# Block-quantised gated feed-forward and causal attention layer with residual additions

A Trainium2 kernel in raw Bass, and a series of changes to it. Each change is traced through the code, then its result is given.

The kernel keeps 8192 rows in `xs` as 64 tiles of 128 and works on them in stages, each an `nc.Block()` with one instruction stream per engine. A first stage quantises the feed-forward weights in blocks of 16 and transposes all weights; `feed_forward` then pipelines tiles through the vector, Pool, tensor and scalar engines, and `project_qkv` splits q and k into three bf16 parts stored to DRAM. `attention` handles 32 groups of four heads, finds row maxima two groups ahead of the scores, and shares `misc_ps` between transposed maxima and transposed outputs. Counting semaphores order the work inside a stage: a wait names the count that must have been reached, and parity slots or a ring of four let neighbouring chunks and groups overlap.

## The inputs

The reference program's inputs, by name, type and shape:

~~~text
L0_attn_x: float32 [8, 1024, 256]
L0_attn_Wq: float32 [256, 256]
L0_attn_Wk: float32 [256, 256]
L0_attn_Wv: float32 [256, 256]
L0_attn_Wo: float32 [256, 256]
L0_ffn_w_gate: float32 [704, 256]
L0_ffn_w_up: float32 [704, 256]
L0_ffn_w_down: float32 [256, 704]
~~~

## The kernel

This version passes the check below. Parts that the changes do not touch are left out, as marked.

~~~python
import numpy as np
import concourse.bass as bass
from concourse import mybir
from contextlib import ExitStack
F32 = mybir.dt.float32
BF16 = mybir.dt.bfloat16
U32 = mybir.dt.uint32
ALU = mybir.AluOpType
ACT = mybir.ActivationFunctionType
AX = mybir.AxisListType
P = 128
BATCH, SEQ, DIM = 8, 1024, 256
HIDDEN = 704
HEADS, DH = 16, 16
ROWS = BATCH * SEQ
TILES = ROWS // P
SEQ_TILES = SEQ // P
KD = DIM // P
KH = -(-HIDDEN // P)
LAST_H = HIDDEN - (KH - 1) * P
BLK = 16
NB_D, NB_H = DIM // BLK, HIDDEN // BLK
EPS = 1e-5
CHUNK = 512
HALF_H = HIDDEN // 2
EXPONENT_BITS = 0x7F800000
HALF_MANTISSA = 0x00400000
MAGIC_SCALE = float(2 ** 22)
MAGIC_FLOOR = 1.5 * MAGIC_SCALE
TIE_DOWN = 1.0 + 2.0 ** -22
SCALE_MIN = 1e-12
GROUP = 4
GROUPS = HEADS // GROUP
STACK = 6 * DH
STACK_MAX = STACK + 2
VPAD = 32
RING = 4
MASKED = -1.0e30
def flat(ap):
    return ap.rearrange("p o c -> p (o c)")
def blocks(ap):
    return ap.rearrange("p (b i) -> p b i", i=BLK)
def spread(ap, n=BLK):
    return ap.unsqueeze(2).broadcast_to([ap.shape[0], ap.shape[1], n])
def build(nc, x_in, wq_in, wk_in, wv_in, wo_in, wg_in, wu_in, wd_in, y_out):
    V, S, G, T = nc.vector, nc.scalar, nc.gpsimd, nc.tensor
    top = ExitStack()
    with top:
        def sem(name):
            return top.enter_context(nc.semaphore(name))
        def sb(ctx, name, shape, dt):
            return ctx.enter_context(nc.sbuf_tensor(name, shape, dt))
        bank = [top.enter_context(nc.psum_tensor(f"bank{i}", [P, CHUNK], F32)) for i in range(4)]
        wide = [top.enter_context(nc.psum_tensor(f"wide{i}", [P, 2, CHUNK], F32)) for i in range(2)]
# ... lines 55 to 65 left out
        qk_parts = [nc.dram_tensor(f"{n}_parts", [3, DIM, ROWS], BF16, kind="Internal").ap() for n in "qk"]
        v_pad = nc.dram_tensor("v_pad", [TILES, P, HEADS, VPAD], F32, kind="Internal").ap()
        max_rows = nc.dram_tensor("max_rows", [BATCH * GROUPS, 2, GROUP * SEQ], BF16, kind="Internal").ap()
        attn_rows = nc.dram_tensor("attn_rows", [ROWS, DIM], F32, kind="Internal").ap()
# ... lines 70 to 72 left out
        with ExitStack() as ctx:
# ... lines 74 to 76 left out
            WN = KH * DIM
# ... lines 78 to 102 left out
            W_BANKS = 4
            with nc.Block() as block:
                @block.sync
                def _(sp):
                    sp.wait_ge(zeroed, 1)
                    for w, src in enumerate((wg_in, wu_in)):
                        full = (KH - 1) * P
                        sp.dma_start(raw[w][:, 0:KH - 1, :],
                                     src[0:full, :].rearrange("(n p) k -> p n k", p=P)).then_inc(w_loaded[w], 16)
                        sp.dma_start(raw[w][0:LAST_H, KH - 1, :], src[full:HIDDEN, :]).then_inc(w_loaded[w], 16)
                    sp.dma_start(raw[2][:, :, :], wd_in.rearrange("(o p) n -> p o n", p=P)).then_inc(w_loaded[2], 16)
                    for w, src in enumerate((wq_in, wk_in, wv_in, wo_in)):
                        sp.dma_start(raw_qkvo[:, w, :, :],
                                     src.rearrange("(o p) k -> p o k", p=P)).then_inc(w_loaded[3], 16)
                    for b in range(BATCH):
                        t = slice(b * SEQ_TILES, (b + 1) * SEQ_TILES)
                        sp.dma_start(xs[:, t, :], x_view[:, t, :]).then_inc(x_loaded[b], 16)
                @block.gpsimd
                def _(pool):
                    G.memset(ident[:], 0.0).then_inc(consts, 1)
                    G.memset(mask_qk[:], 0.0).then_inc(consts, 1)
                    G.memset(mask_kq[:], 0.0).then_inc(consts, 1)
                    G.memset(relu_bias[:], -MAGIC_FLOOR).then_inc(consts, 1)
                    G.memset(minus_half[:], -0.5).then_inc(consts, 1)
                    G.memset(eps_tile[:], EPS).then_inc(consts, 1)
                    pool.wait_ge(consts, 6)
                    G.affine_select(out=ident[:], in_=ident[:], compare_op=ALU.not_equal, fill=1.0, base=0,
                                    pattern=[[-1, P]], channel_multiplier=1).then_inc(consts, 1)
                    G.affine_select(out=mask_qk[:], in_=mask_qk[:], compare_op=ALU.is_ge, fill=MASKED, base=0,
                                    pattern=[[-1, P]], channel_multiplier=1).then_inc(consts, 1)
                    G.affine_select(out=mask_kq[:], in_=mask_kq[:], compare_op=ALU.is_ge, fill=MASKED, base=0,
                                    pattern=[[1, P]], channel_multiplier=-1).then_inc(consts, 1)
                    pool.wait_ge(consts, 7)
                    G.tensor_copy(ident_bf[:], ident[:]).then_inc(consts, 1)
                @block.vector
                def _(dve):
# ... lines 139 to 141 left out
                    for w in range(3):
                        n = WN if w < 2 else KD * HIDDEN
                        nb = n // BLK
                        wr = raw[w][:, :, :].rearrange("p a b -> p (a b)")
                        dve.wait_ge(w_loaded[w], 32 if w < 2 else 16)
                        V.tensor_reduce(amax[:, :nb], blocks(wr), AX.X, ALU.max,
                                        apply_absolute_value=True).then_inc(w_step, 1)
                        dve.wait_ge(w_step, step + 1)
                        V.tensor_scalar(neg_scale[:, :nb], amax[:, :nb], -1.0 / 6.0, -SCALE_MIN, ALU.mult, ALU.min)
# ... lines 151 to 154 left out
                        dve.wait_ge(w_step, step + 3)
                        V.tensor_tensor(blocks(vv[:, :n]), blocks(wr), spread(rec[:, :nb]), ALU.mult).then_inc(w_step, 1)
                        dve.wait_ge(w_step, step + 4)
                        V.tensor_scalar(mm[:, :n].bitcast(U32), vv[:, :n].bitcast(U32), EXPONENT_BITS, HALF_MANTISSA,
                                        ALU.bitwise_and, ALU.bitwise_or).then_inc(w_step, 1)
                        dve.wait_ge(w_step, step + 5)
                        V.tensor_scalar(mm[:, :n], mm[:, :n], 1.5, MAGIC_SCALE, ALU.max, ALU.mult).then_inc(w_step, 1)
                        dve.wait_ge(w_step, step + 6)
                        V.tensor_tensor(uu[:, :n], mm[:, :n], vv[:, :n], ALU.add).then_inc(w_step, 1)
                        dve.wait_ge(w_step, step + 7)
                        V.tensor_tensor(vv[:, :n], mm[:, :n], uu[:, :n], ALU.subtract).then_inc(w_step, 1)
                        dve.wait_ge(w_step, step + 8)
                        V.tensor_tensor(blocks(wr), blocks(vv[:, :n]), spread(neg_scale[:, :nb]),
                                        ALU.mult).then_inc(w_ready, 1)
                        step += 8
                @block.tensor
                def _(pe):
                    pe.wait_ge(consts, 10)
                    for n, (w, src, _, _, _) in enumerate(turns):
                        if w < 3:
                            pe.wait_ge(w_ready, w + 1)
                        else:
                            pe.wait_ge(w_loaded[3], 64)
                        q, slot = divmod(n, 4)
                        if slot == 0 and q >= W_BANKS:
                            pe.wait_ge(w_ev, 4 * (q - W_BANKS + 1))
                        rows, cols = src.shape[0], src.shape[1]
                        T.transpose(bank[q % W_BANKS][0:cols, slot * P:slot * P + rows], src,
                                    ident[0:rows, 0:rows]).then_inc(w_tp, 1)
                @block.scalar
                def _(act):
                    for n, (_, src, dst, cols, rows) in enumerate(turns):
                        q, slot = divmod(n, 4)
                        act.wait_ge(w_tp, min(4 * (q + 1), len(turns)))
                        S.copy(dst, bank[q % W_BANKS][0:cols, slot * P:slot * P + rows]).then_inc(w_ev, 1)
        names = ("stats aggr eps rstd z amax_z nscale_z dscale_z rec_z v_z exp_z magic_z u_z g_z xq xT xT_sb "
# ... lines 191 to 193 left out
        def feed_forward(phase, store):
            base = phase * TILES
            s = ffn_sem
            with ExitStack() as ctx:
# ... lines 198 to 216 left out
                def x_tile(i):
                    return flat(xs[:, bass.ds(i, 1), :])
                def ok(i):
                    return not isinstance(i, int) or 0 <= i < TILES
                def done(eng, name, i):
                    if isinstance(i, int) and base + i < 0:
                        return
                    eng.wait_ge(s[name], i + (base + 1))
                def steps(eng, step):
                    first, last = 2, TILES - 2
                    for i in range(-2, first):
                        step(i, i % 2)
                    with eng.Fori(0, (last - first) // 2) as it:
                        for par in range(2):
                            step(it * 2 + (first + par), par)
                    for i in range(last, TILES + 2):
                        step(i, i % 2)
                with nc.Block() as block:
                    @block.vector
                    def _(dve):
# ... lines 237 to 239 left out
                        def step(i, par):
                            back, front, out = ok(i), ok(i + 2), ok(i - 2)
                            if back:
                                done(dve, "silu", i)
                                done(dve, "gate_up", i)
                                V.tensor_tensor(h[:].rearrange("p (a b) -> p a b", a=2),
                                                silu[:, par, :].rearrange("p (a b) -> p a b", a=2),
                                                up_ps[:, :, 0:HALF_H], ALU.mult).then_inc(s["h"], 1)
                            if out:
                                done(dve, "down", i - 2)
                                V.scalar_tensor_tensor(out=x_tile(i - 2), in0=down_ps[:, 0:DIM], scalar=0.5,
                                                       in1=x_tile(i - 2), op0=ALU.mult,
                                                       op1=ALU.add).then_inc(s["resid"], 1)
                            if front:
                                V.bn_stats(stats[:], x_tile(i + 2)).then_inc(s["stats"], 1)
                            if front:
                                done(dve, "stats", i + 2)
                            if back:
                                done(dve, "h", i)
                                V.tensor_reduce(amax_h[:], blocks(h[:]), AX.X, ALU.max,
                                                apply_absolute_value=True).then_inc(s["amax_h"], 1)
                            if front:
                                V.bn_aggr(aggr[:], stats[:]).then_inc(s["aggr"], 1)
                            if back:
                                done(dve, "amax_h", i)
                                done(dve, "hq", i - 2)
                                V.tensor_scalar(dscale_h[:], amax_h[:], TIE_DOWN / 6.0, SCALE_MIN * TIE_DOWN,
                                                ALU.mult, ALU.max).then_inc(s["dscale_h"], 1)
                                V.tensor_scalar(nscale_h[:, par, :], amax_h[:], -1.0 / 6.0, -SCALE_MIN,
                                                ALU.mult, ALU.min).then_inc(s["nscale_h"], 1)
                                done(dve, "dscale_h", i)
                                V.reciprocal(rec_h[:], dscale_h[:]).then_inc(s["rec_h"], 1)
                                done(dve, "rec_h", i)
                                V.tensor_tensor(blocks(v_h[:]), blocks(h[:]), spread(rec_h[:]),
                                                ALU.mult).then_inc(s["v_h"], 1)
                            if front:
                                done(dve, "rstd", i + 2)
                                V.tensor_scalar(z[:], x_tile(i + 2), aggr[:, 0:1], rstd[:], ALU.subtract,
                                                ALU.mult).then_inc(s["z"], 1)
                            if back:
                                done(dve, "v_h", i)
# ... lines 281 to 283 left out
                            if front:
                                done(dve, "z", i + 2)
                                V.tensor_reduce(amax_z[:], blocks(z[:]), AX.X, ALU.max,
                                                apply_absolute_value=True).then_inc(s["amax_z"], 1)
                                done(dve, "amax_z", i + 2)
                                done(dve, "xq", i)
                                V.tensor_scalar(dscale_z[:], amax_z[:], TIE_DOWN / 6.0, SCALE_MIN * TIE_DOWN,
                                                ALU.mult, ALU.max).then_inc(s["dscale_z"], 1)
                                V.tensor_scalar(nscale_z[:, par, :], amax_z[:], -1.0 / 6.0, -SCALE_MIN,
                                                ALU.mult, ALU.min).then_inc(s["nscale_z"], 1)
                                done(dve, "dscale_z", i + 2)
                                V.reciprocal(rec_z[:], dscale_z[:]).then_inc(s["rec_z"], 1)
                            if back:
                                done(dve, "magic_h", i)
                                V.scalar_tensor_tensor(out=u_h[:], in0=magic_h[:], scalar=MAGIC_FLOOR, in1=v_h[:],
                                                       op0=ALU.add, op1=ALU.add).then_inc(s["u_h"], 1)
                            if front:
                                done(dve, "rec_z", i + 2)
                                V.tensor_tensor(blocks(v_z[:]), blocks(z[:]), spread(rec_z[:]),
                                                ALU.mult).then_inc(s["v_z"], 1)
                                done(dve, "v_z", i + 2)
                                V.tensor_scalar(exp_z[:].bitcast(U32), v_z[:].bitcast(U32), EXPONENT_BITS,
                                                HALF_MANTISSA, ALU.bitwise_and,
                                                ALU.bitwise_or).then_inc(s["exp_z"], 1)
                            if back:
                                done(dve, "u_h", i)
                                done(dve, "hq", i - 1)
                                V.scalar_tensor_tensor(out=g_h[:], in0=magic_h[:], scalar=MAGIC_FLOOR, in1=u_h[:],
                                                       op0=ALU.add, op1=ALU.subtract).then_inc(s["g_h"], 1)
                            if front:
                                done(dve, "magic_z", i + 2)
                                V.scalar_tensor_tensor(out=u_z[:], in0=magic_z[:], scalar=MAGIC_FLOOR, in1=v_z[:],
                                                       op0=ALU.add, op1=ALU.add).then_inc(s["u_z"], 1)
                                done(dve, "u_z", i + 2)
                                done(dve, "xq", i + 1)
                                V.scalar_tensor_tensor(out=g_z[:], in0=magic_z[:], scalar=MAGIC_FLOOR, in1=u_z[:],
                                                       op0=ALU.add, op1=ALU.subtract).then_inc(s["g_z"], 1)
                        steps(dve, step)
                    @block.gpsimd
                    def _(pool):
                        def step(i, par):
                            if ok(i + 2):
                                done(pool, "aggr", i + 2)
                                G.tensor_tensor(eps_var[:], aggr[:, 1:2], eps_tile[:, 0:1],
                                                ALU.add).then_inc(s["eps"], 1)
                                done(pool, "eps", i + 2)
                                done(pool, "z", i + 1)
                                G.tensor_tensor(rstd[:], eps_var[:], minus_half[:, 0:1],
                                                ALU.pow).then_inc(s["rstd"], 1)
                            if ok(i):
                                done(pool, "g_h", i)
                                done(pool, "nscale_h", i)
                                done(pool, "hT", i - 2)
                                G.tensor_tensor(blocks(hq[:, par, :]), blocks(g_h[:]), spread(nscale_h[:, par, :]),
                                                ALU.mult).then_inc(s["hq"], 1)
                            if ok(i + 2):
                                done(pool, "g_z", i + 2)
                                done(pool, "nscale_z", i + 2)
                                done(pool, "xT", i)
                                G.tensor_tensor(blocks(xq[:, par, :]), blocks(g_z[:]), spread(nscale_z[:, par, :]),
                                                ALU.mult).then_inc(s["xq"], 1)
                        steps(pool, step)
                    @block.scalar
                    def _(act):
                        def step(i, par):
                            if ok(i - 1):
                                done(act, "hT", i - 1)
                                done(act, "down", i - 3)
                                other = 1 - par
                                S.copy(hT[:, other, 0:4, :].rearrange("p a b -> p (a b)"), hT_ps[0][:, :])
                                S.copy(hT[:, other, 4, :], hT_ps[1][:, 0:P])
                                S.copy(hT[0:LAST_H, other, 5, :],
                                       hT_ps[1][0:LAST_H, P:2 * P]).then_inc(s["hT_sb"], 1)
                            if ok(i):
                                done(act, "exp_h", i)
                                done(act, "g_h", i - 1)
                                S.activation(magic_h[:], exp_h[:], ACT.Relu, bias=relu_bias[:],
                                             scale=MAGIC_SCALE).then_inc(s["magic_h"], 1)
                            if ok(i + 2):
                                done(act, "exp_z", i + 2)
                                done(act, "g_z", i + 1)
                                S.activation(magic_z[:], exp_z[:], ACT.Relu, bias=relu_bias[:],
                                             scale=MAGIC_SCALE).then_inc(s["magic_z"], 1)
                            if ok(i + 1):
                                done(act, "gate_up", i + 1)
                                done(act, "h", i - 1)
                                S.activation(silu[:, 1 - par, :].rearrange("p (a b) -> p a b", a=2),
                                             gate_ps[:, :, 0:HALF_H], ACT.Silu).then_inc(s["silu"], 1)
                            if ok(i + 2):
                                done(act, "xT", i + 2)
                                done(act, "gate_up", i)
                                S.copy(xT[:, par, :, :].rearrange("p a b -> p (a b)"),
                                       xT_ps[:, 0:DIM]).then_inc(s["xT_sb"], 1)
                        steps(act, step)
# ... lines 378 to 415 left out
                    if store:
                        @block.sync
                        def _(sp):
                            with sp.Fori(0, TILES // 2) as it:
                                sp.wait_ge(s["resid"], it * 2 + (base + 2))
                                sp.dma_start(y_view[:, bass.ds(it * 2, 2), :],
                                             xs[:, bass.ds(it * 2, 2), :]).then_inc(s["stored"], 16)
                            sp.wait_ge(s["stored"], 16 * (TILES // 2))
        qkv_sem = {n: sem(f"qkv_{n}") for n in
                   "stats aggr eps rstd z zT zT_sb qk hi rest mid lo v v_sb pad".split()}
        parts_out = [sem(f"qkv_parts_out{i}") for i in range(2)]
        v_out = [sem(f"qkv_v_out{i}") for i in range(2)]
        def project_qkv():
            s = qkv_sem
            CT = CHUNK // P
            CHUNKS = ROWS // CHUNK
            with ExitStack() as ctx:
                stats = sb(ctx, "qkv_stats", [P, CT, 6], F32)
# ... lines 434 to 443 left out
                v_ps = wide[1]
                def done(eng, name, c):
                    if isinstance(c, int) and c < 0:
                        return
                    eng.wait_ge(s[name], c + 1)
                def has(c):
                    return not isinstance(c, int) or 0 <= c < CHUNKS
                def chunks(eng, step):
                    for c in range(-1, 2):
                        step(c, c % 2, c // 2)
                    with eng.Fori(0, (CHUNKS - 4) // 2) as it:
                        for par in range(2):
                            step(it * 2 + (2 + par), par, it + 1)
                    for c in range(CHUNKS - 2, CHUNKS):
                        step(c, c % 2, c // 2)
                def tile(c, t):
                    return flat(xs[:, bass.ds(c * CT + t, 1), :])
                with nc.Block() as block:
                    @block.vector
                    def _(dve):
                        def step(c, par, turn):
                            work, ahead = has(c), has(c + 1)
                            if ahead:
                                for t in range(CT):
                                    last = V.bn_stats(stats[:, t, :], tile(c + 1, t))
                                last.then_inc(s["stats"], 1)
                                done(dve, "stats", c + 1)
                            if work:
                                for j in range(4):
                                    dve.wait_ge(s["hi"], c * 4 + (j + 1))
                                    V.tensor_tensor(rest[:, j, :], qk_ps[j][:, :], parts[:, par, j, 0, :],
                                                    ALU.subtract).then_inc(s["rest"], 1)
                            if ahead:
                                for t in range(CT):
                                    last = V.bn_aggr(aggr[:, t, :], stats[:, t, :])
                                last.then_inc(s["aggr"], 1)
                            if work:
                                for j in range(4):
                                    dve.wait_ge(s["mid"], c * 4 + (j + 1))
                                    V.tensor_tensor(parts[:, par, j, 2, :], rest[:, j, :], parts[:, par, j, 1, :],
                                                    ALU.subtract).then_inc(s["lo"], 1)
                            if ahead:
                                done(dve, "rstd", c + 1)
                                done(dve, "zT", c)
                                for t in range(CT):
                                    last = V.tensor_scalar(z[:, t, :], tile(c + 1, t), aggr[:, t, 0:1],
                                                           rstd[:, t:t + 1], ALU.subtract, ALU.mult)
                                last.then_inc(s["z"], 1)
                        V.memset(vst[:, :, :, :, DH:VPAD], 0.0).then_inc(s["pad"], 1)
                        dve.wait_ge(s["pad"], 1)
                        V.memset(vst[:, :, :, :, DH:DH + 1], 1.0).then_inc(s["pad"], 1)
                        chunks(dve, step)
                    @block.gpsimd
                    def _(pool):
                        def step(c, par, turn):
                            if has(c + 1):
                                done(pool, "aggr", c + 1)
                                G.tensor_tensor(eps_var[:], aggr[:, :, 1:2].rearrange("p t o -> p (t o)"),
                                                eps_tile[:, :], ALU.add).then_inc(s["eps"], 1)
                                done(pool, "eps", c + 1)
                                done(pool, "z", c)
                                G.tensor_tensor(rstd[:], eps_var[:], minus_half[:, 0:CT],
                                                ALU.pow).then_inc(s["rstd"], 1)
                        chunks(pool, step)
                    @block.tensor
                    def _(pe):
                        def step(c, par, turn):
                            if has(c):
                                done(pe, "zT_sb", c)
                                for j in range(4):
                                    if not (isinstance(c, int) and c == 0):
                                        pe.wait_ge(s["rest"], c * 4 + (j + 1 - 4))
                                    for k in range(KD):
                                        last = T.matmul(qk_ps[j][:, :],
                                                        wqkvoT[:, j // 2, k, (j % 2) * P:(j % 2 + 1) * P],
                                                        zT[:, par, k, :], start=k == 0, stop=k == KD - 1)
                                    last.then_inc(s["qk"], 1)
                                for u in range(2):
                                    if not (isinstance(c, int) and c == 0):
                                        pe.wait_ge(s["v_sb"], c * 2 + (u + 1 - 2))
                                    for t in range(2):
                                        for k in range(KD):
                                            last = T.matmul(v_ps[:, u, t * DIM:(t + 1) * DIM],
                                                            zT[:, par, k, (2 * u + t) * P:(2 * u + t + 1) * P],
                                                            wqkvoT[:, 2, k, :], start=k == 0, stop=k == KD - 1)
                                    last.then_inc(s["v"], 1)
                            if has(c + 1):
                                done(pe, "z", c + 1)
                                done(pe, "zT_sb", c)
                                for t in range(CT):
                                    for k in range(KD):
                                        last = T.transpose(zT_ps[:, k, t * P:(t + 1) * P],
                                                           z[:, t, k * P:(k + 1) * P], ident[:])
                                last.then_inc(s["zT"], 1)
                        chunks(pe, step)
                    @block.scalar
                    def _(act):
                        act.wait_ge(s["pad"], 2)
                        def step(c, par, turn):
                            if has(c):
                                if not (isinstance(c, int) and c < 2):
                                    act.wait_ge(parts_out[par], turn * 64)
                                    act.wait_ge(v_out[par], turn * 16)
                                for j in range(4):
                                    act.wait_ge(s["qk"], c * 4 + (j + 1))
                                    S.copy(parts[:, par, j, 0, :], qk_ps[j][:, :]).then_inc(s["hi"], 1)
                                for j in range(4):
                                    act.wait_ge(s["rest"], c * 4 + (j + 1))
                                    S.copy(parts[:, par, j, 1, :], rest[:, j, :]).then_inc(s["mid"], 1)
                                for u in range(2):
                                    act.wait_ge(s["v"], c * 2 + (u + 1))
                                    S.copy(vst[:, par, 2 * u:2 * u + 2, :, 0:DH],
                                           v_ps[:, u, :].rearrange("p (t h d) -> p t h d", t=2, h=HEADS)
                                           ).then_inc(s["v_sb"], 1)
                            if has(c + 1):
                                done(act, "zT", c + 1)
                                for k in range(KD):
                                    last = S.copy(zT[:, 1 - par, k, :], zT_ps[:, k, :])
                                last.then_inc(s["zT_sb"], 1)
                        chunks(act, step)
                    @block.sync
                    def _(sp):
                        def step(c, par, turn):
                            if not has(c):
                                return
                            sp.wait_ge(s["v_sb"], c * 2 + 2)
                            sp.dma_start(v_pad[bass.ds(c * CT, CT), :, :, :].rearrange("t p h d -> p t (h d)"),
                                         vst[:, par, :, :, :].rearrange("p t h d -> p t (h d)")
                                         ).then_inc(v_out[par], 16)
                            sp.wait_ge(s["lo"], c * 4 + 4)
                            for j in range(4):
                                m = (j % 2) * P
                                sp.dma_start(qk_parts[j // 2][:, m:m + P, bass.ds(c * CHUNK, CHUNK)]
                                             .rearrange("a p c -> p a c"), parts[:, par, j, :, :]
                                             ).then_inc(parts_out[par], 16)
                        chunks(sp, step)
                        for par in range(2):
                            sp.wait_ge(v_out[par], 16 * (CHUNKS // 2))
                            sp.wait_ge(parts_out[par], 64 * (CHUNKS // 2))
        att_sem = {n: sem(f"att_{n}") for n in
                   ("ones smax reduced mx mT m_hi m_lo m_stored scoresA scoresB probsA probsB pv o_sb oT "
                    "rl ao filled").split()}
        stack_loaded = [sem(f"stack_loaded{r}") for r in range(RING)]
        max_loaded = [sem(f"max_loaded{r}") for r in range(RING)]
        ao_stored = [sem(f"ao_stored{r}") for r in range(2)]
        def attention():
            s = att_sem
            NG = BATCH * GROUPS
            STEPS = [(0, t) for t in range(4)] + [(1, t) for t in range(8)]
            NS = len(STEPS)
            UNITS = [(h, t, c) for h in range(GROUP) for t in range(SEQ_TILES) for c in range(1 + t // 4)]
            NU = len(UNITS)
            PER_STEP = NU // NS
            LOADS = 6 + 1
            with ExitStack() as ctx:
# ... lines 599 to 610 left out
                pairs = (("scoresA", "probsA"), ("scoresB", "probsB"))
                def once(eng, name, n, k):
                    value = n + k
                    if isinstance(value, int) and value <= 0:
                        return
                    eng.wait_ge(s[name], value)
                def groups(eng, group):
                    with eng.Fori(0, BATCH - 1) as b:
                        for g in range(GROUPS):
                            group(b, g, False)
                    for g in range(GROUPS):
                        group(BATCH - 1, g, True)
                def later(b, g, ahead, last):
                    if last and g + ahead >= GROUPS:
                        return None
                    return b + (g + ahead) // GROUPS, (g + ahead) % GROUPS
                with nc.Block() as block:
                    @block.sync
                    def _(sp):
                        def fill(b, g):
# ... lines 631 to 635 left out
                            for part, times in ((0, 3), (1, 2), (2, 1)):
                                for n in range(times):
                                    sp.dma_start(qs[at:at + DH, r, :, :], q[part]).then_inc(stack_loaded[r], 16)
                                    sp.dma_start(ks[at:at + DH, r, :, :], k[n]).then_inc(stack_loaded[r], 16)
                                    at += DH
                            sp.dma_start(vs[:, r, :, :, :].rearrange("p t h d -> p t (h d)"),
# ... lines 642 to 664 left out
                        for g in range(2):
                            send_max(0, g)
                        def group(b, g, last):
                            n = b * GROUPS + g
                            nxt = later(b, g, 3, last)
                            if nxt:
                                once(sp, "pv", n * NS, 0)
                                fill(*nxt)
                            send_out(b, g, 0)
                            nxt = later(b, g, 2, last)
                            if nxt:
                                send_max(*nxt)
                            send_out(b, g, 1)
                        groups(sp, group)
                        for j in range(2):
                            sp.wait_ge(ao_stored[j], 16 * NG)
                    def loaded(eng, b, g):
                        eng.wait_ge(stack_loaded[g % RING], b * (16 * 13) + 16 * 13)
                    @block.tensor
                    def _(pe):
                        pe.wait_ge(s["filled"], 1)
                        def max_units(b, g, lo, hi):
                            r = g % RING
                            n = b * GROUPS + g
                            for u in range(lo, hi):
                                h, t, c = UNITS[u]
                                ps = smax_ps[u % 2]
                                once(pe, "reduced", n * NU, u - 1)
                                w = min(CHUNK, (t + 1) * P - c * CHUNK)
                                diag = c == t // 4
                                mm = T.matmul(ps[:, 0:w], qs[0:STACK, r, h, t * P:(t + 1) * P],
                                              ks[0:STACK, r, h, c * CHUNK:c * CHUNK + w], start=True, stop=True)
                                if diag:
                                    mm = T.matmul(ps[:, w - P:w], ident_bf[:], mask_qk[:], start=False, stop=True,
                                                  skip_group_check=True)
                                mm.then_inc(s["smax"], 1)
                        def turn_max(b, g):
                            n = b * GROUPS + g
                            once(pe, "mx", n, 1)
                            once(pe, "m_lo", n, 0)
                            T.transpose(misc_ps[0:GROUP * SEQ_TILES, 0:P], row_max[:], ident[:]).then_inc(s["mT"], 1)
                        def score_pair(b, g, i, pair):
                            r = g % RING
                            n = b * GROUPS + g
                            j, t = STEPS[i]
                            first = max(0, t - 4 * j) * P
# ... lines 711 to 734 left out
                                              probs[:, h // 2, i % 2, h % 2, 0:w],
                                              start=t == 0, stop=t == 4 * j + 3)
                            mm.then_inc(s["pv"], 1)
                        def turn_out(b, g, j):
                            n = b * GROUPS + g
                            once(pe, "o_sb", n * 2, j + 1)
                            if isinstance(n, int):
                                once(pe, "m_lo", 0, min(n + 2, NG))
                            else:
                                once(pe, "m_lo", n, 2)
                            once(pe, "ao", n * 2, j)
                            for t in range(4):
                                mm = T.transpose(misc_ps[:, t * P:(t + 1) * P], o_sb[:, t * P:(t + 1) * P], ident[:])
                            mm.then_inc(s["oT"], 1)
                        for g in range(2):
                            loaded(pe, 0, g)
                            max_units(0, g, 0, NU)
                            turn_max(0, g)
                        def group(b, g, last):
                            nxt = later(b, g, 2, last)
                            pe.wait_ge(max_loaded[g % RING], b * 16 + 16)
# ... lines 756 to 867 left out
        def project_out():
            s = out_sem
            CT = CHUNK // P
            CHUNKS = ROWS // CHUNK
# ... lines 872 to 875 left out
                def done(eng, name, c):
                    if isinstance(c, int) and c < 0:
                        return
                    eng.wait_ge(s[name], c + 1)
                def chunks(eng, step):
                    for c in range(2):
                        step(c, c)
                    with eng.Fori(0, (CHUNKS - 2) // 2) as it:
                        for par in range(2):
                            step(it * 2 + (2 + par), par)
                with nc.Block() as block:
                    @block.sync
                    def _(sp):
                        def step(c, par):
                            done(sp, "aT", c - 2)
                            sp.dma_start(a[:, par, :, :], attn_rows[bass.ds(c * CHUNK, CHUNK), :]
                                         .rearrange("(t p) c -> p t c", p=P)).then_inc(a_loaded[par], 16)
                        chunks(sp, step)
                    @block.tensor
                    def _(pe):
                        for par in range(2):
                            pass
                        def step(c, par, turn):
                            pe.wait_ge(a_loaded[par], turn * 16 + 16)
                            done(pe, "aT_sb", c - 1)
                            for t in range(CT):
                                for k in range(KD):
                                    last = T.transpose(aT_ps[:, k, t * P:(t + 1) * P],
                                                       a[:, par, t, k * P:(k + 1) * P], ident[:])
                            last.then_inc(s["aT"], 1)
                            done(pe, "aT_sb", c)
                            done(pe, "resid", c - 1)
                            for t in range(CT):
                                for k in range(KD):
                                    last = T.matmul(proj_ps[:, t // 2, (t % 2) * DIM:(t % 2 + 1) * DIM],
                                                    aT[:, par, k, t * P:(t + 1) * P], wqkvoT[:, 3, k, :],
                                                    start=k == 0, stop=k == KD - 1)
                            last.then_inc(s["proj"], 1)
                        for c in range(2):
                            step(c, c, 0)
                        with pe.Fori(0, (CHUNKS - 2) // 2) as it:
                            for par in range(2):
                                step(it * 2 + (2 + par), par, it + 1)
                    @block.scalar
                    def _(act):
                        def step(c, par):
                            done(act, "aT", c)
                            done(act, "proj", c - 2)
                            for k in range(KD):
                                last = S.copy(aT[:, par, k, :], aT_ps[:, k, :])
                            last.then_inc(s["aT_sb"], 1)
                        chunks(act, step)
                    @block.vector
                    def _(dve):
                        def step(c, par):
                            done(dve, "proj", c)
                            for u in range(2):
                                rows = xs[:, bass.ds(c * CT + 2 * u, 2), :].rearrange("p t c -> p (t c)")
                                last = V.tensor_tensor(rows, proj_ps[:, u, :], rows, ALU.add)
                            last.then_inc(s["resid"], 1)
                        chunks(dve, step)
# ... lines 937 to 941 left out
_INS = ["L0_attn_x", "L0_attn_Wq", "L0_attn_Wk", "L0_attn_Wv", "L0_attn_Wo", "L0_ffn_w_gate", "L0_ffn_w_up",
        "L0_ffn_w_down"]
def kernel(**inputs):
# ... lines 945 to 950 left out
    for name in _INS:
        a = _np.ascontiguousarray(inputs[name])
        arrays[f"in_{name}"] = a
        args.append(nc.dram_tensor(f"in_{name}", a.shape, _mybir.dt.from_np(a.dtype), kind="ExternalInput").ap())
    shape = arrays["in_L0_attn_x"].shape
    args.append(nc.dram_tensor("out_y", shape, _mybir.dt.float32, kind="ExternalOutput").ap())
# ... lines 957 to 960 left out
~~~

## The check

Each version is built for the chip and then run in the instruction-level simulator with its race detector on. The run must end, and the outputs must be finite and agree with the reference within bounds. A version can fail by a data race (a PSUM bank conflict among them), a semaphore race, a deadlock, NaN or inf, wrong values, a read of memory that it has not written, or a refusal by the build. The simulator fills memory that was never written with NaN and refuses most reads of bytes that still belong to an earlier tile.

## Change 1, to the kernel above

~~~diff
--- before.py
+++ after.py
@@ -422,9 +422,7 @@
                                              xs[:, bass.ds(it * 2, 2), :]).then_inc(s["stored"], 16)
                             sp.wait_ge(s["stored"], 16 * (TILES // 2))
         qkv_sem = {n: sem(f"qkv_{n}") for n in
-                   "stats aggr eps rstd z zT zT_sb qk hi rest mid lo v v_sb pad".split()}
-        parts_out = [sem(f"qkv_parts_out{i}") for i in range(2)]
-        v_out = [sem(f"qkv_v_out{i}") for i in range(2)]
+                   "stats aggr eps rstd z zT zT_sb qk hi rest mid lo parts_out v v_sb v_out pad".split()}
         def project_qkv():
             s = qkv_sem
             CT = CHUNK // P
@@ -450,18 +448,18 @@
                     return not isinstance(c, int) or 0 <= c < CHUNKS
                 def chunks(eng, step):
                     for c in range(-1, 2):
-                        step(c, c % 2, c // 2)
+                        step(c, c % 2)
                     with eng.Fori(0, (CHUNKS - 4) // 2) as it:
                         for par in range(2):
-                            step(it * 2 + (2 + par), par, it + 1)
+                            step(it * 2 + (2 + par), par)
                     for c in range(CHUNKS - 2, CHUNKS):
-                        step(c, c % 2, c // 2)
+                        step(c, c % 2)
                 def tile(c, t):
                     return flat(xs[:, bass.ds(c * CT + t, 1), :])
                 with nc.Block() as block:
                     @block.vector
                     def _(dve):
-                        def step(c, par, turn):
+                        def step(c, par):
                             work, ahead = has(c), has(c + 1)
                             if ahead:
                                 for t in range(CT):
@@ -495,7 +493,7 @@
                         chunks(dve, step)
                     @block.gpsimd
                     def _(pool):
-                        def step(c, par, turn):
+                        def step(c, par):
                             if has(c + 1):
                                 done(pool, "aggr", c + 1)
                                 G.tensor_tensor(eps_var[:], aggr[:, :, 1:2].rearrange("p t o -> p (t o)"),
@@ -507,7 +505,7 @@
                         chunks(pool, step)
                     @block.tensor
                     def _(pe):
-                        def step(c, par, turn):
+                        def step(c, par):
                             if has(c):
                                 done(pe, "zT_sb", c)
                                 for j in range(4):
@@ -539,11 +537,11 @@
                     @block.scalar
                     def _(act):
                         act.wait_ge(s["pad"], 2)
-                        def step(c, par, turn):
+                        def step(c, par):
                             if has(c):
                                 if not (isinstance(c, int) and c < 2):
-                                    act.wait_ge(parts_out[par], turn * 64)
-                                    act.wait_ge(v_out[par], turn * 16)
+                                    act.wait_ge(s["parts_out"], c * 64 + (64 - 128))
+                                    act.wait_ge(s["v_out"], c * 16 + (16 - 32))
                                 for j in range(4):
                                     act.wait_ge(s["qk"], c * 4 + (j + 1))
                                     S.copy(parts[:, par, j, 0, :], qk_ps[j][:, :]).then_inc(s["hi"], 1)
@@ -563,23 +561,22 @@
                         chunks(act, step)
                     @block.sync
                     def _(sp):
-                        def step(c, par, turn):
+                        def step(c, par):
                             if not has(c):
                                 return
                             sp.wait_ge(s["v_sb"], c * 2 + 2)
                             sp.dma_start(v_pad[bass.ds(c * CT, CT), :, :, :].rearrange("t p h d -> p t (h d)"),
                                          vst[:, par, :, :, :].rearrange("p t h d -> p t (h d)")
-                                         ).then_inc(v_out[par], 16)
+                                         ).then_inc(s["v_out"], 16)
                             sp.wait_ge(s["lo"], c * 4 + 4)
                             for j in range(4):
                                 m = (j % 2) * P
                                 sp.dma_start(qk_parts[j // 2][:, m:m + P, bass.ds(c * CHUNK, CHUNK)]
                                              .rearrange("a p c -> p a c"), parts[:, par, j, :, :]
-                                             ).then_inc(parts_out[par], 16)
+                                             ).then_inc(s["parts_out"], 16)
                         chunks(sp, step)
-                        for par in range(2):
-                            sp.wait_ge(v_out[par], 16 * (CHUNKS // 2))
-                            sp.wait_ge(parts_out[par], 64 * (CHUNKS // 2))
+                        sp.wait_ge(s["v_out"], 16 * CHUNKS)
+                        sp.wait_ge(s["parts_out"], 64 * CHUNKS)
         att_sem = {n: sem(f"att_{n}") for n in
                    ("ones smax reduced mx mT m_hi m_lo m_stored scoresA scoresB probsA probsB pv o_sb oT "
                     "rl ao filled").split()}
@@ -693,7 +690,7 @@
                                 w = min(CHUNK, (t + 1) * P - c * CHUNK)
                                 diag = c == t // 4
                                 mm = T.matmul(ps[:, 0:w], qs[0:STACK, r, h, t * P:(t + 1) * P],
-                                              ks[0:STACK, r, h, c * CHUNK:c * CHUNK + w], start=True, stop=True)
+                                              ks[0:STACK, r, h, c * CHUNK:c * CHUNK + w], start=True, stop=not diag)
                                 if diag:
                                     mm = T.matmul(ps[:, w - P:w], ident_bf[:], mask_qk[:], start=False, stop=True,
                                                   skip_group_check=True)
@@ -701,7 +698,7 @@
                         def turn_max(b, g):
                             n = b * GROUPS + g
                             once(pe, "mx", n, 1)
-                            once(pe, "m_lo", n, 0)
+                            once(pe, "ao", n * 2, 0 if g >= 0 else 0)
                             T.transpose(misc_ps[0:GROUP * SEQ_TILES, 0:P], row_max[:], ident[:]).then_inc(s["mT"], 1)
                         def score_pair(b, g, i, pair):
                             r = g % RING
~~~

The per-parity semaphores `parts_out` and `v_out` become one of each, `stop` in `max_units` becomes `not diag`, and `turn_max` waits on `ao` instead of `m_lo`. Two things are to be checked: whether the shared counts prove that chunk `c - 2` has left `parts` and `vst` before they are rewritten, and whether `ao` can reach `n * 2` when `turn_max` waits for it.

Each chunk's four stores of `parts` add 4 * 16 = 64 to `parts_out`. The scalar engine skips the wait for integer `c` below 2, and the sync engine issues chunk 1's stores on `v_sb` and `lo` alone, so eight stores of chunks 0 and 1 can be in flight on one counter. At `c` = 2 the scalar engine waits for 2 * 64 + (64 - 128) = 64 of a possible 128. The Trainium skill's page "DMA: Bandwidth & Descriptors" states that a DMA's increments come from engines finishing independently, so a later DMA in flight can fill the count of an earlier one. Chunk 1's increments can complete the 64 while a chunk 0 store still reads `parts[:, 0]`, which `S.copy(parts[:, par, j, 0, :], ...)` then rewrites. The wait is a semaphore race. `v_out` at 16 of 32 has the same defect but stands one line later.

In `turn_max`, `n` = 1 waits in the prologue for `ao` at 2, both halves of group 0, whose `turn_out` lies behind it in the tensor stream. That is a second fault, a deadlock. `attention` is a later stage than `project_qkv`, each an `nc.Block()`, so the projection's wait is met first.

Verdict: it fails with a semaphore race.

Result: the version failed with a semaphore race.

~~~text
SemaphoreRace: Activation (I-8800) waits for semaphore $165 qkv_parts_out >= 64, which can be met by SP (I-1919) (incremented it to 16), SP (I-1920) (incremented it to 32), SP (I-1921) (incremented it to 48), SP (I-1922) (incremented it to 64) and also by SP (I-1926) (incremented it to 80), SP (I-1927) (incremented it to 96), SP (I-1928) (incremented it to 112), SP (I-1929) (incremented it to 128): on hardware the wait may pass after either.
~~~

## Change 2, to the kernel above

~~~diff
--- before.py
+++ after.py
@@ -169,7 +169,7 @@
                         step += 8
                 @block.tensor
                 def _(pe):
-                    pe.wait_ge(consts, 10)
+                    pe.wait_ge(consts, 9)
                     for n, (w, src, _, _, _) in enumerate(turns):
                         if w < 3:
                             pe.wait_ge(w_ready, w + 1)
@@ -252,13 +252,12 @@
                                                        op1=ALU.add).then_inc(s["resid"], 1)
                             if front:
                                 V.bn_stats(stats[:], x_tile(i + 2)).then_inc(s["stats"], 1)
-                            if front:
-                                done(dve, "stats", i + 2)
                             if back:
                                 done(dve, "h", i)
                                 V.tensor_reduce(amax_h[:], blocks(h[:]), AX.X, ALU.max,
                                                 apply_absolute_value=True).then_inc(s["amax_h"], 1)
                             if front:
+                                done(dve, "stats", i + 2)
                                 V.bn_aggr(aggr[:], stats[:]).then_inc(s["aggr"], 1)
                             if back:
                                 done(dve, "amax_h", i)
@@ -324,8 +323,8 @@
                         def step(i, par):
                             if ok(i + 2):
                                 done(pool, "aggr", i + 2)
-                                G.tensor_tensor(eps_var[:], aggr[:, 1:2], eps_tile[:, 0:1],
-                                                ALU.add).then_inc(s["eps"], 1)
+                                G.tensor_scalar(eps_var[:], aggr[:, 1:2], EPS, 1.0, ALU.add,
+                                                ALU.mult).then_inc(s["eps"], 1)
                                 done(pool, "eps", i + 2)
                                 done(pool, "z", i + 1)
                                 G.tensor_tensor(rstd[:], eps_var[:], minus_half[:, 0:1],
~~~

The weight transposes wait for `consts` at 9 instead of 10, the `stats` wait moves down to `bn_aggr`, and `eps_var` is computed with an immediate `EPS`. Two things are to be checked: whether `consts` at 9 guarantees that `ident` is complete before the tensor engine reads it, and whether `bn_aggr` still reads `stats` only after `bn_stats` for the same tile has finished.

Six memsets bring `consts` to 6, and Pool waits for that. Three `affine_select` calls bring it to 9, the first writing `ident`, and `G.tensor_copy(ident_bf[:], ident[:])` brings it to 10. The Trainium skill's page "GPSIMD Engine Reference" states that each core starts an instruction after finishing its share of the previous one, and that an instruction completes when all eight cores have. The increments thus arrive in issue order, and 9 covers `ident` and both masks. The weight transposes read `src` and `ident`, never `ident_bf`. Its printed reader, `max_units`, comes after tensor waits on `z`, which needs `rstd`, which Pool issues behind the copy.

`bn_stats` adds one to `stats` per tile, and `done(dve, "stats", i + 2)` asks for `i + 2 + base + 1` directly before `bn_aggr`. The reduce between them reads `h` and writes `amax_h` only. The next `bn_stats` follows this step's `rstd` wait, which lies behind `aggr`.

`eps_tile` was filled with `EPS`, so (variance + `EPS`) * 1.0 is the same sum.

Verdict: it passes the check.

Result: the version passed the check.

## Change 3, to the kernel above

~~~diff
--- before.py
+++ after.py
@@ -223,7 +223,7 @@
                         return
                     eng.wait_ge(s[name], i + (base + 1))
                 def steps(eng, step):
-                    first, last = 2, TILES - 2
+                    first, last = 4, TILES - 2
                     for i in range(-2, first):
                         step(i, i % 2)
                     with eng.Fori(0, (last - first) // 2) as it:
@@ -615,7 +615,9 @@
                         return
                     eng.wait_ge(s[name], value)
                 def groups(eng, group):
-                    with eng.Fori(0, BATCH - 1) as b:
+                    for g in range(GROUPS):
+                        group(0, g, False)
+                    with eng.Fori(1, BATCH - 1) as b:
                         for g in range(GROUPS):
                             group(b, g, False)
                     for g in range(GROUPS):
~~~

The feed-forward `steps` unrolls two more tiles before its loop, and the attention `groups` unrolls batch 0 and starts its loop at 1. Two things are to be checked: whether `groups` visits every batch once, with the waits of batch 0 still correct for integer `b`, and whether `steps` visits every tile once with `par` equal to the tile's parity.

`groups` issues `group(0, g, False)` for four `g`, then loops `b` from 1 to 6, then issues `group(BATCH - 1, g, True)` for batch 7: 4 + 24 + 4 = 32 groups, each once. With integer `b` = 0, `n` is 0 to 3. `once` skips values of 0 or less, where the loop's register form waited for 0 and passed at once. `turn_out` takes its integer branch, `min(n + 2, NG)`, which gives 2 to 5, the same as `n + 2`. `loaded` asks for 208, the 13 loads of one fill, and `max_loaded` for 16. `later` with `last` false still gives batch 1 once `g + ahead` reaches 4.

`TILES` is 64, so `steps` issues -2 to 3, then (62 - 4) // 2 = 29 trips of two covering 4 to 61, then 62 to 65. `par` is `i % 2` in the unrolled steps and the parity of `it * 2 + (4 + par)` in the loop. For tiles 2 and 3, `ok` is true for every offset from `i - 2` to `i + 2`, as it is for a loop index, so their work is complete.

Verdict: it passes the check.

Result: the version passed the check.
